# A change to a kernel

A Trainium2 kernel in raw Bass. Each change is traced through the code before it is run; then its result is given, and at the end why.

## The inputs

From the reference program:

~~~python
kernel_name = 'mk_rec_standalone_d1_rec_r8_7a23cd'
~~~

The reference program's inputs, by name, type and shape:

~~~text
r_dense_inputs: float32 [2048, 13]
r_sparse_inputs: int32 [2048, 26]
L0_rec_emb_tables: float32 [26, 12500, 64]
L0_rec_bot_W0: float32 [13, 512]
L0_rec_bot_b0: float32 [512]
L0_rec_bot_g0: float32 [512]
L0_rec_bot_beta0: float32 [512]
L0_rec_bot_W1: float32 [512, 256]
L0_rec_bot_b1: float32 [256]
L0_rec_bot_g1: float32 [256]
L0_rec_bot_beta1: float32 [256]
L0_rec_bot_W2: float32 [256, 64]
L0_rec_bot_b2: float32 [64]
L0_rec_bot_g2: float32 [64]
L0_rec_bot_beta2: float32 [64]
L0_rec_top_W0: float32 [415, 512]
L0_rec_top_b0: float32 [512]
L0_rec_top_g0: float32 [512]
L0_rec_top_beta0: float32 [512]
L0_rec_top_W1: float32 [512, 256]
L0_rec_top_b1: float32 [256]
L0_rec_top_g1: float32 [256]
L0_rec_top_beta1: float32 [256]
L0_rec_top_W2: float32 [256, 1]
L0_rec_top_b2: float32 [1]
L0_rec_top_g2: float32 [1]
L0_rec_top_beta2: float32 [1]
~~~

## The kernel

This version passes the check below.

~~~python
from contextlib import ExitStack
import concourse.bass as bass
from concourse import mybir
F32 = mybir.dt.float32
F32R = mybir.dt.float32r
I32 = mybir.dt.int32
U32 = mybir.dt.uint32
ALU = mybir.AluOpType
ACT = mybir.ActivationFunctionType
P = 128
B = 2048
NF = 26
V = NF + 1
D = 64
VOCAB = 12500
DENSE = 13
H0, H1 = 512, 256
K0, K1 = H0 // P, H1 // P
EPS = 1e-5
QUAD = 32
NQ = P // QUAD
ZC = 7
UNIT = P // 2
PARTS = B // (2 * UNIT)
SLOTS = 3
LOOPS = (PARTS - 1) // SLOTS
LAST = PARTS - 1
LAST_SLOT = LAST % SLOTS
LAST_GROUPS = ((0, 8), (8, 12), (12, 13))
HALF = H0 // 2
TP = NF // 2
GROUP = 4
GROUPS = -(-TP // GROUP)
RX = UNIT // NQ
ZM = NF
CHUNK = 512
CHUNKS = B // CHUNK
CU = CHUNK // UNIT
PW = NF
PARAMS = {}
for _net in ("bot", "top"):
    for _layer, _w in ((0, K0), (1, K1), (2, 1)):
        for _what in ("b", "g", "beta"):
            PARAMS[_net, _what, _layer] = (sum(w for _, w in PARAMS.values()), _w)
PARAMS["top", "W", 2] = (sum(w for _, w in PARAMS.values()), K1)
NPARAM = sum(w for _, w in PARAMS.values())
def group_pairs(g):
    return range(g * GROUP, min((g + 1) * GROUP, TP))
def quadrant_columns(q):
    return min(ZC, NF - ZC * q)
def rec_program(nc, idx, table, dense_t, params, identity, bw0, bw1, bw2, tw0x, twx, tw1, out):
    ctx = ExitStack()
    with ctx:
        def sb(name, shape, dt=F32):
            return ctx.enter_context(nc.sbuf_tensor(name, shape, dt))
        def ps(name, shape):
            return ctx.enter_context(nc.psum_tensor(name, shape, F32))
        def sem(name):
            return ctx.enter_context(nc.semaphore(name))
        idx_raw = sb("idx_raw", [P, PARTS * PW], I32)
        idx_neg = sb("idx_neg", [P, PARTS * PW])
        idx_wrapped = sb("idx_wrapped", [P, PARTS * PW])
        idx_clamped = sb("idx_clamped", [P, (PARTS + SLOTS) * PW])
        table_base = sb("table_base", [P, PW], I32)
        stage = sb("stage", [P, SLOTS, PW], U32)
        emb = sb("emb", [P, SLOTS, TP, 2, D])
        emb_last = emb[:, LAST_SLOT, :, :, :].rearrange("p k h d -> p (k h d)").rearrange(
            "p (h k d) -> p h k d", h=2, k=TP)
        TT = sb("TT", [P, 2, UNIT, V])
        Zs = sb("Zs", [P, ZC, 2 * UNIT])
        pre0 = sb("pre0", [P, 2, HALF])
        x_all = sb("x_all", [P, B])
        h0_block = sb("h0_block", [P, 2, CHUNK])
        h0_part = h0_block[:, 0, :].rearrange("p (k b) -> p k b", k=K0)
        hidden0 = {"hi": sb("hidden0_hi", [P, K0, B], F32R), "lo": sb("hidden0_lo", [P, K0, B], F32R)}
        hidden1 = sb("hidden1", [P, K1, B])
        dense_sb = hidden1[0:DENSE, 0, :]
        par = sb("par", [P, NPARAM])
        ident = sb("ident", [P, P])
        bw0_sb = sb("bw0_sb", [DENSE, H0])
        w1_sb = {"bot": sb("bw1_sb", [P, K0, H1]), "top": sb("tw1_sb", [P, K0, H1])}
        w1_scaled = {"hi": sb("w1_hi", [P, K0, H1], F32R), "lo": sb("w1_lo", [P, K0, H1], F32R)}
        bw2_sb = sb("bw2_sb", [P, K1, 2 * D])
        w2_scaled = sb("w2_scaled", [P, K1, 2 * D])
        tw0_sb = sb("tw0_sb", [P, ZC, H0])
        twx_sb = sb("twx_sb", [P, H0])
        stats = {("bot", 0): sb("stats_b0", [P, K0, CHUNKS, 6]), ("bot", 1): sb("stats_b1", [P, K1, CHUNKS, 6]),
                 ("bot", 2): sb("stats_b2", [P, 1, CHUNKS, 6]), ("top", 0): sb("stats_t0", [P, K0, PARTS, 6]),
                 ("top", 1): sb("stats_t1", [P, K1, CHUNKS, 6])}
        norm = {key: sb("norm_%s%d" % key, [P, 10, K0]) for key in
                [(n, l) for n in ("bot", "top") for l in range(3)]}
        moments = {key: sb("moments_%s%d" % key, [P, K0, 2]) for key in stats}
        bias1 = {"bot": sb("bias1_bot", [P, K1]), "top": sb("bias1_top", [P, K1])}
        bias2 = {"bot": sb("bias2_bot", [P, 1]), "top": sb("bias2_top", [P, 1])}
        shift_w1 = sb("shift_w1", [P, H1])
        shift_w2 = sb("shift_w2", [P, K1])
        tw2_rep = sb("tw2_rep", [P, K1, QUAD])
        ones = sb("ones", [P, P])
        idle_operand = sb("idle_operand", [P, CHUNK], mybir.dt.bfloat16)
        eps_col = sb("eps_col", [P, 1])
        mean_of = sb("mean_of", [P, P])
        logits = sb("logits", [P, CHUNK])
        logit_sum = sb("logit_sum", [P, 1])
        neg_mean = sb("neg_mean", [P, 1])
        logit_sq = sb("logit_sq", [P, CHUNK])
        sq_sum = sb("sq_sum", [P, 1])
        prob = sb("prob", [P, UNIT, CU])
        tr_bank = [ps("tr_bank%d" % k, [P, GROUP * P]) for k in range(2)]
        z_bank = [ps("z_bank%d" % k, [P, 512]) for k in range(2)]
        l0_bank = [ps("l0_bank%d" % k, [P, 512]) for k in range(K0)]
        last_tr_bank = [tr_bank[0], tr_bank[1], z_bank[1]]
        out_bank = [bank[:, :] for bank in l0_bank]
        small = tr_bank[1]
        idx_loaded = sem("idx_loaded")
        bottom_loaded = sem("bottom_loaded")
        bw1_loaded = sem("bw1_loaded")
        ident_loaded = sem("ident_loaded")
        top_loaded = sem("top_loaded")
        base_ready = sem("base_ready")
        idx_step = sem("idx_step")
        cleared = sem("cleared")
        consts_ready = sem("consts_ready")
        slot_open = sem("slot_open")
        part_started = sem("part_started")
        landed = [[sem("landed%d_%d" % (s, g)) for g in range(GROUPS)] for s in range(SLOTS)]
        landed_last = [[sem("landed_last%d_%d" % (h, g)) for g in range(len(LAST_GROUPS))] for h in range(2)]
        transposed = sem("transposed")
        tt_written = sem("tt_written")
        tt_x_written = sem("tt_x_written")
        z_started = sem("z_started")
        z_done = sem("z_done")
        z_taken_v = sem("z_taken_v")
        z_taken_a = sem("z_taken_a")
        l0_done = sem("l0_done")
        l0_relu = sem("l0_relu")
        top0_stats = sem("top0_stats")
        h0_hi = {net: sem("h0_hi_" + net) for net in ("bot", "top")}
        h0_lo = {net: sem("h0_lo_" + net) for net in ("bot", "top")}
        shift_summed = {net: sem("shift_summed_" + net) for net in ("bot", "top")}
        lo_done = {net: sem("lo_done_" + net) for net in ("bot", "top")}
        last_transposed = sem("last_transposed")
        last_tt_v = sem("last_tt_v")
        last_tt_a = sem("last_tt_a")
        last_z_done = sem("last_z_done")
        last_taken_v = sem("last_taken_v")
        last_taken_a = sem("last_taken_a")
        last_l0 = sem("last_l0")
        pre0_a = sem("pre0_a")
        pre0_v = sem("pre0_v")
        last_backs = sem("last_backs")
        h0_lo_last = sem("h0_lo_last")
        last_hi = sem("last_hi")
        last_relu_a = sem("last_relu_a")
        last_relu_v = sem("last_relu_v")
        mm_done = {k: sem("mm_done_%s%d" % k) for k in (("bot", 0), ("bot", 1), ("bot", 2), ("top", 1))}
        relu_done = {k: sem("relu_done_%s%d" % k) for k in mm_done}
        stats_done = {k: sem("stats_done_%s%d" % k) for k in mm_done}
        bn_step = {k: sem("bn_step_%s%d" % k) for k in norm}
        scale_ready = {k: sem("scale_ready_%s%d" % k) for k in norm}
        std_ready = {k: sem("std_ready_%s%d" % k) for k in norm}
        coef_ready = {k: sem("coef_ready_%s%d" % k) for k in norm}
        scaled_v = {k: sem("scaled_v_%s%d" % k) for k in (("bot", 0), ("bot", 1), ("top", 0), ("top", 1))}
        scaled_a = {k: sem("scaled_a_%s%d" % k) for k in (("bot", 0), ("top", 0))}
        fold_done = {k: sem("fold_done_%s%d" % k) for k in scaled_v}
        bias_ready = {k: sem("bias_ready_%s%d" % k) for k in scaled_v}
        x_ready = sem("x_ready")
        logits_done = sem("logits_done")
        logit_summed = sem("logit_summed")
        mean_ready = sem("mean_ready")
        sq_summed = sem("sq_summed")
        mean_done = sem("mean_done")
        sqmean_done = sem("sqmean_done")
        prob_ready = sem("prob_ready")
        stored = sem("stored")
        def p_col(net, what, layer):
            at, width = PARAMS[net, what, layer]
            return par[:, at:at + width]
        def layer_width(net, layer):
            return PARAMS[net, "b", layer][1]
        def take_z(copy, bank, h, quadrants, x0=0, x1=RX):
            for j in quadrants:
                src = bank[QUAD * j:QUAD * j + V, x0 * ZM:x1 * ZM].rearrange("p (x c) -> p x c", c=ZM)
                for q in range(NQ):
                    w = quadrant_columns(q)
                    dst = Zs[QUAD * q:QUAD * q + V, 0:w, :].rearrange(
                        "p c (h x j) -> p h x j c", h=2, j=NQ)[:, h, x0:x1, j, :]
                    last = copy(dst, src[:, :, ZC * q:ZC * q + w])
            return last
        def last_blocks(g):
            k0, k1 = LAST_GROUPS[g]
            return [(k, min(k + 2, k1)) for k in range(k0, k1, 2)]
        def last_tt(copy, h, g, f):
            nb, n0 = len(last_blocks(g)), 2 * LAST_GROUPS[g][0]
            src = last_tr_bank[g][f * D:(f + 1) * D, 0:nb * P].rearrange("p (j e b) -> p j e b", j=nb, e=2)
            if g == len(LAST_GROUPS) - 1:
                return copy(TT[0:D, h, :, n0:n0 + 2].rearrange("p b e -> p e b"), src[:, 0, :, :])
            dst = TT[0:D, h, :, n0:n0 + 4 * nb].rearrange("p b (j n) -> p j n b", n=4)
            return copy(dst[:, :, 2 * f:2 * f + 2, :], src)
        def upper_copies(n):
            return n - n // len(LAST_GROUPS)
        def last_columns(h):
            return slice(LAST * 2 * UNIT + h * UNIT, LAST * 2 * UNIT + (h + 1) * UNIT)
        def act_copy(dst, src):
            return nc.scalar.activation(dst, src, ACT.Copy)
        block = ctx.enter_context(nc.Block())
        @block.sync
        def _(sp):
            sp.dma_start(idx_raw[:, :], idx).then_inc(idx_loaded, 16)
            sp.dma_start(dense_sb[:, :], dense_t).then_inc(bottom_loaded, 16)
            sp.dma_start(bw0_sb[:, :], bw0).then_inc(bottom_loaded, 16)
            sp.dma_start(par[:, :], params).then_inc(bottom_loaded, 16)
            sp.dma_start(w1_sb["bot"][:, :, :], bw1.rearrange("(k p) n -> p k n", p=P)).then_inc(bw1_loaded, 16)
            for dup in range(2):
                sp.dma_start(bw2_sb[:, :, dup * D:(dup + 1) * D],
                             bw2.rearrange("(k p) n -> p k n", p=P)).then_inc(bw1_loaded, 16)
            sp.dma_start(ident[:, :], identity).then_inc(ident_loaded, 16)
            sp.dma_start(tw0_sb[:, :, :], tw0x).then_inc(top_loaded, 16)
            sp.dma_start(twx_sb[:, :], twx).then_inc(top_loaded, 16)
            sp.dma_start(w1_sb["top"][:, :, :], tw1.rearrange("(k p) n -> p k n", p=P)).then_inc(top_loaded, 16)
            sp.wait_ge(prob_ready, 1)
            sp.dma_start(out, prob[0:P:QUAD, :, :].rearrange("p a b -> p (a b)")).then_inc(stored, 16)
            sp.wait_ge(stored, 16)
        @block.gpsimd
        def _(pool):
            for e in range(2):
                pool.iota(table_base[e * UNIT:(e + 1) * UNIT, :], pattern=[[2 * VOCAB, TP], [0, 2]],
                          base=e * VOCAB, channel_multiplier=0).then_inc(base_ready, 1)
            with pool.Fori(0, LOOPS) as it:
                for s in range(SLOTS):
                    pool.wait_ge(slot_open, it * SLOTS + (s + 1))
                    pool.sem_inc(part_started, 1)
                    for k in range(TP):
                        for h in range(2):
                            col = 2 * k + h
                            pool.indirect_dma_start(
                                out=emb[:, s, k, h, :], out_offset=None, in_=table,
                                in_offset=bass.IndirectOffsetOnAxis(ap=stage[:, s, col:col + 1], axis=0),
                            ).then_inc(landed[s][k // GROUP], 16)
            pool.wait_ge(slot_open, PARTS)
            pool.sem_inc(part_started, 1)
            for h in range(2):
                for g, (k0, k1) in enumerate(LAST_GROUPS):
                    for k in range(k0, k1):
                        col = 2 * k + h
                        pool.indirect_dma_start(
                            out=emb_last[:, h, k, :], out_offset=None, in_=table,
                            in_offset=bass.IndirectOffsetOnAxis(ap=stage[:, LAST_SLOT, col:col + 1], axis=0),
                        ).then_inc(landed_last[h][g], 16)
            for n, o in enumerate((0, 2, 1, 3)):
                pool.wait_ge(last_hi, n + 1)
                part = slice(LAST * 2 * UNIT, B)
                pool.tensor_tensor(hidden0["lo"][:, o, part], h0_part[:, o, :], hidden0["hi"][:, o, part],
                                   ALU.subtract).then_inc(h0_lo_last, 1)
        @block.tensor
        def _(pe):
            def keep_clock(n, bank):
                for _ in range(n):
                    nc.tensor.matmul(bank[:, :], idle_operand[:, 0:P], idle_operand[:, :], start=True, stop=True)
            def layer_out(net, layer, k):
                if k >= len(out_bank):
                    pe.wait_ge(relu_done[net, layer], k - len(out_bank) + 1)
                return out_bank[k % len(out_bank)]
            def fold_shift(net, weights, layer, width):
                pe.wait_ge(coef_ready[net, layer], 1)
                shift = norm[net, layer][:, 9, :]
                kn = layer_width(net, layer)
                for o in range(width):
                    for k in range(kn):
                        mm = nc.tensor.matmul(small[:, o:o + 1], weights[:, k, o * P:(o + 1) * P],
                                              shift[:, k:k + 1], start=(k == 0), stop=(k == kn - 1))
                mm.then_inc(fold_done[net, layer], 1)
            def layer1(net):
                order = [(0, scaled_v, 1), (2, scaled_a, 1), (1, scaled_v, 2), (3, scaled_a, 2)]
                pe.wait_ge(h0_lo[net], CHUNKS * K0 if net == "bot" else LAST * K0)
                if net == "top":
                    pe.wait_ge(h0_lo_last, K0)
                for ch in range(CHUNKS):
                    if ch == 1:
                        pe.wait_ge(shift_summed[net], K0)
                        for o in range(K1):
                            fold = nc.tensor.matmul(small[:, o:o + 1], shift_w1[:, o * P:(o + 1) * P],
                                                    ones[:, 0:1], start=True, stop=True)
                        fold.then_inc(fold_done[net, 0], 1)
                    for o in range(K1):
                        bank = layer_out(net, 1, ch * K1 + o)
                        for n, (k, scaled, count) in enumerate(order):
                            if ch == 0 and o == 0:
                                pe.wait_ge(scaled[net, 0], count)
                            for part in ("hi", "lo"):
                                nc.tensor.matmul(bank, w1_scaled["hi"][:, k, o * P:(o + 1) * P],
                                                 hidden0[part][:, k, ch * CHUNK:(ch + 1) * CHUNK],
                                                 start=(n == 0 and part == "hi"), stop=False)
                        for n, (k, _, _) in enumerate(order):
                            if ch == 0 and o == 0:
                                pe.wait_ge(lo_done[net], n + 1)
                            mm = nc.tensor.matmul(bank, w1_scaled["lo"][:, k, o * P:(o + 1) * P],
                                                  hidden0["hi"][:, k, ch * CHUNK:(ch + 1) * CHUNK],
                                                  start=False, stop=(n == K0 - 1))
                        mm.then_inc(mm_done[net, 1], 1)
            pe.wait_ge(bottom_loaded, 48)
            for ch in range(CHUNKS):
                for o in range(K0):
                    bank = layer_out("bot", 0, ch * K0 + o)
                    nc.tensor.matmul(bank, bw0_sb[:, o * P:(o + 1) * P], dense_sb[:, ch * CHUNK:(ch + 1) * CHUNK],
                                     start=True, stop=True).then_inc(mm_done["bot", 0], 1)
            pe.wait_ge(bw1_loaded, 48)
            pe.wait_ge(relu_done["bot", 0], CHUNKS * K0)
            layer1("bot")
            pe.wait_ge(bias_ready["bot", 0], 1)
            fold_shift("bot", bw2_sb, 1, 1)
            pe.wait_ge(scaled_v["bot", 1], 1)
            pe.wait_ge(relu_done["bot", 1], CHUNKS * K1)
            for ch in range(CHUNKS):
                bank = layer_out("bot", 2, ch)
                for k in range(K1):
                    mm = nc.tensor.matmul(bank, w2_scaled[:, k, :], hidden1[:, k, ch * CHUNK:(ch + 1) * CHUNK],
                                          start=(k == 0), stop=(k == K1 - 1))
                mm.then_inc(mm_done["bot", 2], 1)
            pe.wait_ge(bias_ready["bot", 1], 1)
            pe.wait_ge(ident_loaded, 16)
            pe.wait_ge(top_loaded, 48)
            pe.wait_ge(cleared, 1)
            with pe.Fori(0, LOOPS) as it:
                for s in range(SLOTS):
                    i = it * SLOTS + s
                    for g in range(GROUPS):
                        pairs = group_pairs(g)
                        if g == GROUPS - 1:
                            keep_clock(8, z_bank[0])
                        pe.wait_ge(landed[s][g], (it + 1) * (len(pairs) * 2 * 16))
                        if g >= 2:
                            pe.wait_ge(tt_written, i * GROUPS + (g - 1))
                        for c, k in enumerate(pairs):
                            tr = nc.tensor.transpose(tr_bank[g % 2][:, c * P:(c + 1) * P],
                                                     emb[:, s, k, :, :].rearrange("p h d -> p (h d)"),
                                                     ident[:, :])
                        tr.then_inc(transposed, 1)
                    pe.wait_ge(tt_written, (i + 1) * GROUPS)
                    pe.wait_ge(tt_x_written, i + 1)
                    pe.sem_inc(z_started, 1)
                    for h in range(2):
                        bank = z_bank[h]
                        for x in range(RX):
                            for j in range(NQ):
                                one = TT[h * D:(h + 1) * D, 0, x * NQ + j, :]
                                mm = nc.tensor.matmul(bank[QUAD * j:QUAD * j + V, x * ZM:(x + 1) * ZM],
                                                      one, one[:, 1:V], start=True, stop=True)
                        mm.then_inc(z_done, 1)
                    keep_clock(7, tr_bank[0])
                    pe.wait_ge(z_taken_v, (i + 1) * 2)
                    pe.wait_ge(z_taken_a, (i + 1) * 2)
                    for o in range(K0):
                        acc = l0_bank[o][:, 0:2 * UNIT]
                        cols = slice(o * P, (o + 1) * P)
                        nc.tensor.matmul(acc, twx_sb[:, cols], x_all[:, bass.ds(i * (2 * UNIT), 2 * UNIT)],
                                         start=True, stop=False)
                        for c in range(ZC):
                            mm = nc.tensor.matmul(acc, tw0_sb[:, c, cols], Zs[:, c, :],
                                                  start=False, stop=(c == ZC - 1))
                        mm.then_inc(l0_done, 1)
            def last_transposes(h, g):
                pe.wait_ge(landed_last[h][g], (LAST_GROUPS[g][1] - LAST_GROUPS[g][0]) * 16)
                for c, (k, k_end) in enumerate(last_blocks(g)):
                    tr = nc.tensor.transpose(last_tr_bank[g][0:(k_end - k) * D, c * P:(c + 1) * P],
                                             emb_last[:, h, k:k_end, :].rearrange("p k d -> p (k d)"),
                                             ident[:, :])
                tr.then_inc(last_transposed, 1)
            def last_z(h):
                pe.wait_ge(last_tt_v, (h + 1) * len(LAST_GROUPS))
                pe.wait_ge(last_tt_a, upper_copies((h + 1) * len(LAST_GROUPS)))
                pe.wait_ge(tt_x_written, PARTS)
                for y in range(2):
                    for x in range(y * RX // 2, (y + 1) * RX // 2):
                        for j in range(NQ):
                            one = TT[0:D, h, x * NQ + j, :]
                            mm = nc.tensor.matmul(z_bank[y][QUAD * j:QUAD * j + V, x * ZM:(x + 1) * ZM],
                                                  one, one[:, 1:V], start=True, stop=True)
                    mm.then_inc(last_z_done, 1)
            def last_layer0(h, t, columns):
                for c in columns:
                    for f in range(2):
                        acc = l0_bank[t][f * UNIT:(f + 1) * UNIT, 0:P]
                        cols = slice(f * HALF + t * P, f * HALF + (t + 1) * P)
                        if c < 0:
                            mm = nc.tensor.matmul(acc, x_all[:, last_columns(h)], twx_sb[:, cols],
                                                  start=True, stop=False)
                        else:
                            mm = nc.tensor.matmul(acc, Zs[:, c, h * UNIT:(h + 1) * UNIT],
                                                  tw0_sb[:, c, cols], start=False, stop=(c == ZC - 1))
                return mm
            def last_back(h, t, copied, relu):
                pe.wait_ge(copied, h + 1)
                if h > 0:
                    pe.wait_ge(relu, h)
                nc.tensor.transpose(l0_bank[2 + t][:, 0:P], pre0[:, h, t * P:(t + 1) * P],
                                    ident[:, :]).then_inc(last_backs, 1)
            def last_layer0_with_back(h):
                pe.wait_ge(last_taken_v, (h + 1) * 2)
                pe.wait_ge(last_taken_a, (h + 1) * 2)
                last_layer0(h, 0, range(-1, ZC)).then_inc(last_l0, 1)
                last_layer0(h, 1, range(-1, 3))
                last_back(h, 0, pre0_a, last_relu_a)
                last_layer0(h, 1, range(3, ZC)).then_inc(last_l0, 1)
            for g in range(len(LAST_GROUPS)):
                last_transposes(0, g)
            keep_clock(7, z_bank[0])
            last_z(0)
            last_transposes(1, 0)
            keep_clock(2, tr_bank[1])
            pe.wait_ge(l0_relu, LAST * K0)
            last_layer0_with_back(0)
            last_transposes(1, 1)
            last_transposes(1, 2)
            last_back(0, 1, pre0_v, last_relu_v)
            keep_clock(1, z_bank[0])
            last_z(1)
            keep_clock(5, tr_bank[1])
            last_layer0_with_back(1)
            last_back(1, 1, pre0_v, last_relu_v)
            keep_clock(15, z_bank[0])
            layer1("top")
            keep_clock(16, z_bank[0])
            pe.wait_ge(scaled_v["top", 1], 1)
            pe.wait_ge(relu_done["top", 1], CHUNKS * K1)
            for k in range(K1):
                for j in range(CHUNKS):
                    mm = nc.tensor.matmul(out_bank[0][QUAD * j:QUAD * (j + 1), :], tw2_rep[:, k, :],
                                          hidden1[:, k, j * CHUNK:(j + 1) * CHUNK],
                                          start=(k == 0), stop=(k == K1 - 1))
                    if (k, j) == (0, CHUNKS - 1):
                        pe.wait_ge(scaled_v["top", 1], 2)
                        pe.wait_ge(bias_ready["top", 0], 1)
                        for kb in range(K1):
                            fold = nc.tensor.matmul(small[:, 8:9], ones[:, :], shift_w2[:, kb:kb + 1],
                                                    start=(kb == 0), stop=(kb == K1 - 1))
                        fold.then_inc(fold_done["top", 1], 1)
            mm.then_inc(logits_done, 1)
            keep_clock(3, z_bank[0])
            pe.wait_ge(logit_summed, 1)
            nc.tensor.matmul(out_bank[1][:, 0:1], mean_of[:, :], logit_sum[:, :],
                             start=True, stop=True).then_inc(mean_done, 1)
            pe.wait_ge(sq_summed, 1)
            nc.tensor.matmul(out_bank[2][:, 0:1], mean_of[:, :], sq_sum[:, :],
                             start=True, stop=True).then_inc(sqmean_done, 1)
        @block.scalar
        def _(act):
            def relu_blocks(net, layer, blocks, dest, bias):
                for n, (o, ch) in enumerate(blocks):
                    act.wait_ge(mm_done[net, layer], n + 1)
                    nc.scalar.activation(dest[:, o, ch * CHUNK:(ch + 1) * CHUNK], out_bank[n % len(out_bank)],
                                         ACT.Relu, bias=bias[:, o:o + 1]).then_inc(relu_done[net, layer], 1)
            def std(net, layer, var, ready, count):
                act.wait_ge(ready, count)
                nc.scalar.activation(norm[net, layer][:, 1, 0:layer_width(net, layer)], var, ACT.Sqrt,
                                     bias=eps_col[:, :]).then_inc(std_ready[net, layer], 1)
            def layer_std(net, layer):
                std(net, layer, moments[net, layer][:, 0:layer_width(net, layer), 1], bn_step[net, layer], 1)
            def layer1(net):
                layer_std(net, 0)
                act.wait_ge(scale_ready[net, 0], 1)
                for k in range(K0 // 2, K0):
                    nc.scalar.activation(w1_scaled["hi"][:, k, :], w1_sb[net][:, k, :], ACT.Copy,
                                         scale=norm[net, 0][:, 8, k:k + 1]).then_inc(scaled_a[net, 0], 1)
                act.wait_ge(bias_ready[net, 0], 1)
                relu_blocks(net, 1, [(o, ch) for ch in range(CHUNKS) for o in range(K1)], hidden1, bias1[net])
            act.wait_ge(bottom_loaded, 48)
            for n in range(CHUNKS * K0):
                ch, o = divmod(n, K0)
                bank, bias = out_bank[n % len(out_bank)], p_col("bot", "b", 0)[:, o:o + 1]
                act.wait_ge(mm_done["bot", 0], n + 1)
                nc.scalar.activation(hidden0["hi"][:, o, ch * CHUNK:(ch + 1) * CHUNK], bank, ACT.Relu,
                                     bias=bias).then_inc(h0_hi["bot"], 1)
                if n >= 2:
                    act.wait_ge(h0_lo["bot"], n - 1)
                nc.scalar.activation(h0_block[:, n % 2, :], bank, ACT.Relu,
                                     bias=bias).then_inc(relu_done["bot", 0], 1)
            act.wait_ge(bw1_loaded, 48)
            layer1("bot")
            layer_std("bot", 1)
            act.wait_ge(bias_ready["bot", 1], 1)
            relu_blocks("bot", 2, [(0, ch) for ch in range(CHUNKS)], x_all[:, :].rearrange("p (a b) -> p a b", a=1),
                        bias2["bot"])
            layer_std("bot", 2)
            act.wait_ge(coef_ready["bot", 2], 1)
            nc.scalar.activation(x_all[:, :], x_all[:, :], ACT.Identity, scale=norm["bot", 2][:, 8, 0:1],
                                 bias=norm["bot", 2][:, 9, 0:1]).then_inc(x_ready, 1)
            act.wait_ge(x_ready, 1)
            act.wait_ge(cleared, 1)
            with act.Fori(0, LOOPS) as it:
                for s in range(SLOTS):
                    i = it * SLOTS + s
                    for h in range(2):
                        half = slice(h * D, (h + 1) * D)
                        last = nc.scalar.activation(TT[half, 0, :, NF:V].rearrange("p b v -> p (b v)"),
                                                    x_all[half, bass.ds(i * (2 * UNIT) + h * UNIT, UNIT)],
                                                    ACT.Copy)
                    last.then_inc(tt_x_written, 1)
                    for h in range(2):
                        act.wait_ge(z_done, i * 2 + (h + 1))
                        take_z(act_copy, z_bank[h], h, (2, 3)).then_inc(z_taken_a, 1)
                    for o in range(K0):
                        act.wait_ge(l0_done, i * K0 + (o + 1))
                        nc.scalar.activation(h0_part[:, o, :], l0_bank[o][:, 0:2 * UNIT], ACT.Relu,
                                             bias=p_col("top", "b", 0)[:, o:o + 1]).then_inc(h0_hi["top"], 1)
                        nc.scalar.activation(hidden0["hi"][:, o, bass.ds(i * (2 * UNIT), 2 * UNIT)],
                                             l0_bank[o][:, 0:2 * UNIT], ACT.Relu,
                                             bias=p_col("top", "b", 0)[:, o:o + 1]).then_inc(l0_relu, 1)
            for h in range(2):
                last = nc.scalar.activation(TT[0:D, h, :, NF:V].rearrange("p b v -> p (b v)"),
                                            x_all[0:D, last_columns(h)], ACT.Copy)
            last.then_inc(tt_x_written, 1)
            def last_upper(h, g):
                act.wait_ge(last_transposed, h * len(LAST_GROUPS) + g + 1)
                last_tt(act_copy, h, g, 1).then_inc(last_tt_a, 1)
            for h in range(2):
                for g in range(h, len(LAST_GROUPS) - 1):
                    last_upper(h, g)
                for y in range(2):
                    act.wait_ge(last_z_done, h * 2 + y + 1)
                    take_z(act_copy, z_bank[y], h, (2, 3), y * RX // 2, (y + 1) * RX // 2).then_inc(last_taken_a, 1)
                if h == 0:
                    last_upper(1, 0)
                act.wait_ge(last_l0, h * 2 + 1)
                nc.scalar.activation(pre0[:, h, 0:P], l0_bank[0][:, 0:P], ACT.Copy).then_inc(pre0_a, 1)
                act.wait_ge(last_backs, h * 2 + 1)
                for f in range(2):
                    last = nc.scalar.activation(h0_part[:, 2 * f, h * UNIT:(h + 1) * UNIT],
                                                l0_bank[2][:, f * UNIT:(f + 1) * UNIT], ACT.Relu,
                                                bias=p_col("top", "b", 0)[:, 2 * f:2 * f + 1])
                last.then_inc(last_relu_a, 1)
            for o, relu in ((0, last_relu_a), (2, last_relu_a), (1, last_relu_v), (3, last_relu_v)):
                act.wait_ge(relu, 2)
                nc.scalar.activation(hidden0["hi"][:, o, LAST * 2 * UNIT:B], h0_part[:, o, :],
                                     ACT.Copy).then_inc(last_hi, 1)
            act.wait_ge(top_loaded, 48)
            layer1("top")
            layer_std("top", 1)
            act.wait_ge(logits_done, 1)
            act.wait_ge(bias_ready["top", 1], 1)
            nc.scalar.activation(logits[:, :], out_bank[0], ACT.Relu, bias=bias2["top"][:, :],
                                 accum_out=logit_sum[:, :]).then_inc(logit_summed, 1)
            act.wait_ge(logit_summed, 1)
            act.wait_ge(mean_ready, 1)
            nc.scalar.activation(logit_sq[:, :], logits[:, :], ACT.Square, bias=neg_mean[:, :],
                                 accum_out=sq_sum[:, :]).then_inc(sq_summed, 1)
            std("top", 2, out_bank[2][:, 0:1], sqmean_done, 1)
            act.wait_ge(coef_ready["top", 2], 1)
            nc.scalar.activation(prob[:, :, :].rearrange("p b u -> p u b"),
                                 logits[:, :].rearrange("p (u b) -> p u b", u=CU), ACT.Sigmoid,
                                 scale=norm["top", 2][:, 8, 0:1],
                                 bias=norm["top", 2][:, 9, 0:1]).then_inc(prob_ready, 1)
        @block.vector
        def _(dve):
            def chain(semaphore, count):
                done = [count]
                def step(ins):
                    done[0] += 1
                    ins.then_inc(semaphore, 1)
                    dve.wait_ge(semaphore, done[0])
                return step
            def block_stats(net, layer, blocks, src):
                for n, (o, ch) in enumerate(blocks):
                    dve.wait_ge(relu_done[net, layer], n + 1)
                    last = nc.vector.bn_stats(stats[net, layer][:, o, ch, :],
                                              src[:, o, ch * CHUNK:(ch + 1) * CHUNK])
                last.then_inc(stats_done[net, layer], 1)
                dve.wait_ge(stats_done[net, layer], 1)
            def scale_of(net, layer, step):
                v = norm[net, layer]
                w = layer_width(net, layer)
                dve.wait_ge(std_ready[net, layer], 1)
                step(nc.vector.reciprocal(v[:, 2, 0:w], v[:, 1, 0:w]))
                nc.vector.tensor_tensor(v[:, 3, 0:w], v[:, 2, 0:w], p_col(net, "g", layer), ALU.mult)
                step(nc.vector.tensor_tensor(v[:, 4, 0:w], v[:, 2, 0:w], v[:, 2, 0:w], ALU.mult))
                step(nc.vector.scalar_tensor_tensor(out=v[:, 5, 0:w], in0=v[:, 4, 0:w], scalar=-0.5,
                                                    in1=v[:, 0, 0:w], op0=ALU.mult, op1=ALU.mult))
                nc.vector.scalar_tensor_tensor(out=v[:, 8, 0:w], in0=v[:, 5, 0:w], scalar=1.5, in1=v[:, 3, 0:w],
                                               op0=ALU.add, op1=ALU.mult).then_inc(scale_ready[net, layer], 1)
                dve.wait_ge(scale_ready[net, layer], 1)
            def aggregate(net, layer, blocks):
                for k in blocks:
                    last = nc.vector.bn_aggr(moments[net, layer][:, k, :],
                                             stats[net, layer][:, k, :, :].rearrange("p a b -> p (a b)"))
                return last
            def coefficients(net, layer, scale_weights=None, blocks=None):
                v = norm[net, layer]
                w = layer_width(net, layer)
                step = chain(bn_step[net, layer], 0)
                step(aggregate(net, layer, range(w) if blocks is None else blocks))
                mean, var = moments[net, layer][:, 0:w, 0], moments[net, layer][:, 0:w, 1]
                step(nc.vector.tensor_scalar_add(v[:, 0, 0:w], var, EPS))
                scale_of(net, layer, step)
                if scale_weights:
                    scale_weights()
                step(nc.vector.tensor_tensor(v[:, 7, 0:w], v[:, 8, 0:w], mean, ALU.mult))
                nc.vector.tensor_tensor(v[:, 9, 0:w], p_col(net, "beta", layer), v[:, 7, 0:w],
                                        ALU.subtract).then_inc(coef_ready[net, layer], 1)
            def layer1(net, blocks=None):
                def scale_w1():
                    for k in range(K0 // 2):
                        nc.vector.tensor_scalar_mul(w1_scaled["hi"][:, k, :], w1_sb[net][:, k, :],
                                                    norm[net, 0][:, 8, k:k + 1]).then_inc(scaled_v[net, 0], 1)
                    for k, hi, count in ((0, scaled_v, 1), (2, scaled_a, 1), (1, scaled_v, 2), (3, scaled_a, 2)):
                        dve.wait_ge(hi[net, 0], count)
                        nc.vector.scalar_tensor_tensor(
                            out=w1_scaled["lo"][:, k, :], in0=w1_sb[net][:, k, :], scalar=norm[net, 0][:, 8, k:k + 1],
                            in1=w1_scaled["hi"][:, k, :], op0=ALU.mult, op1=ALU.subtract).then_inc(lo_done[net], 1)
                coefficients(net, 0, scale_w1, blocks)
                dve.wait_ge(coef_ready[net, 0], 1)
                step = chain(shift_summed[net], 0)
                shift = norm[net, 0][:, 9, :]
                step(nc.vector.tensor_scalar_mul(shift_w1[:, :], w1_sb[net][:, 0, :], shift[:, 0:1]))
                for k in range(1, K0):
                    step(nc.vector.scalar_tensor_tensor(
                        out=shift_w1[:, :], in0=w1_sb[net][:, k, :], scalar=shift[:, k:k + 1],
                        in1=shift_w1[:, :], op0=ALU.mult, op1=ALU.add))
                dve.wait_ge(fold_done[net, 0], 1)
                nc.vector.tensor_tensor(bias1[net][:, :], small[:, 0:K1], p_col(net, "b", 1),
                                        ALU.add).then_inc(bias_ready[net, 0], 1)
                block_stats(net, 1, [(o, ch) for ch in range(CHUNKS) for o in range(K1)], hidden1)
            def make_rows(step, cols):
                step(nc.vector.tensor_scalar(idx_neg[:, cols], idx_raw[:, cols], 0.0, float(VOCAB),
                                             ALU.is_lt, ALU.mult))
                step(nc.vector.tensor_tensor(idx_wrapped[:, cols], idx_raw[:, cols], idx_neg[:, cols], ALU.add))
                step(nc.vector.tensor_scalar(idx_clamped[:, cols], idx_wrapped[:, cols], 0.0, float(VOCAB - 1),
                                             ALU.max, ALU.min))
            def stage_part(s, cols):
                nc.vector.tensor_tensor(stage[:, s, :], idx_clamped[:, cols], table_base[:, :],
                                        ALU.add).then_inc(slot_open, 1)
            dve.wait_ge(idx_loaded, 16)
            step = chain(idx_step, 0)
            make_rows(step, slice(0, SLOTS * PW))
            dve.wait_ge(base_ready, 2)
            for s in range(SLOTS):
                stage_part(s, slice(s * PW, (s + 1) * PW))
            make_rows(step, slice(SLOTS * PW, PARTS * PW))
            nc.vector.memset(Zs[:, :, :], 0.0).then_inc(cleared, 1)
            nc.vector.memset(idx_clamped[:, PARTS * PW:(PARTS + SLOTS) * PW], 0.0).then_inc(consts_ready, 1)
            nc.vector.memset(idle_operand[:, :], 0.0).then_inc(consts_ready, 1)
            nc.vector.memset(ones[:, :], 1.0).then_inc(consts_ready, 1)
            nc.vector.memset(eps_col[:, :], EPS).then_inc(consts_ready, 1)
            nc.vector.memset(mean_of[:, :], 1.0 / (QUAD * B)).then_inc(consts_ready, 1)
            dve.wait_ge(consts_ready, 5)
            dve.wait_ge(bottom_loaded, 48)
            for n in range(CHUNKS * K0):
                ch, o = divmod(n, K0)
                dve.wait_ge(relu_done["bot", 0], n + 1)
                nc.vector.bn_stats(stats["bot", 0][:, o, ch, :], h0_block[:, n % 2, :])
                dve.wait_ge(h0_hi["bot"], n + 1)
                cols = slice(ch * CHUNK, (ch + 1) * CHUNK)
                nc.vector.tensor_tensor(hidden0["lo"][:, o, cols], h0_block[:, n % 2, :],
                                        hidden0["hi"][:, o, cols], ALU.subtract).then_inc(h0_lo["bot"], 1)
            dve.wait_ge(h0_lo["bot"], CHUNKS * K0)
            dve.wait_ge(bw1_loaded, 48)
            layer1("bot")
            coefficients("bot", 1)
            for k in range(K1):
                last = nc.vector.tensor_scalar_mul(w2_scaled[:, k, :], bw2_sb[:, k, :], norm["bot", 1][:, 8, k:k + 1])
            last.then_inc(scaled_v["bot", 1], 1)
            dve.wait_ge(fold_done["bot", 1], 1)
            nc.vector.tensor_tensor(bias2["bot"][:, :], small[:, 0:1], p_col("bot", "b", 2),
                                    ALU.add).then_inc(bias_ready["bot", 1], 1)
            block_stats("bot", 2, [(0, ch) for ch in range(CHUNKS)], x_all[:, :].rearrange("p (a b) -> p a b", a=1))
            coefficients("bot", 2)
            dve.wait_ge(cleared, 1)
            with dve.Fori(0, LOOPS) as it:
                for s in range(SLOTS):
                    i = it * SLOTS + s
                    for g in range(GROUPS):
                        n0, w = 2 * group_pairs(g)[0], 2 * len(group_pairs(g))
                        dve.wait_ge(transposed, i * GROUPS + (g + 1))
                        nc.vector.tensor_copy(
                            TT[:, 0, :, n0:n0 + w].rearrange("p b n -> p n b"),
                            tr_bank[g % 2][:, 0:w * UNIT].rearrange("p (n b) -> p n b", n=w),
                        ).then_inc(tt_written, 1)
                    stage_part(s, bass.ds((i + SLOTS) * PW, PW))
                    for h in range(2):
                        dve.wait_ge(z_done, i * 2 + (h + 1))
                        take_z(nc.vector.tensor_copy, z_bank[h], h, (0, 1)).then_inc(z_taken_v, 1)
                    for o in range(K0):
                        dve.wait_ge(l0_relu, i * K0 + (o + 1))
                        nc.vector.bn_stats(stats["top", 0][:, o, bass.ds(i, 1), :].rearrange("p a b -> p (a b)"),
                                           h0_part[:, o, :]).then_inc(top0_stats, 1)
                        part = bass.ds(i * (2 * UNIT), 2 * UNIT)
                        nc.vector.tensor_tensor(hidden0["lo"][:, o, part], h0_part[:, o, :],
                                                hidden0["hi"][:, o, part], ALU.subtract).then_inc(h0_lo["top"], 1)
            def last_stats(o):
                nc.vector.bn_stats(stats["top", 0][:, o, LAST, :],
                                   h0_part[:, o, :]).then_inc(top0_stats, 1)
            def last_lower(h, g):
                dve.wait_ge(last_transposed, h * len(LAST_GROUPS) + g + 1)
                last_tt(nc.vector.tensor_copy, h, g, 0).then_inc(last_tt_v, 1)
            def last_take(h):
                for y in range(2):
                    dve.wait_ge(last_z_done, h * 2 + y + 1)
                    take_z(nc.vector.tensor_copy, z_bank[y], h, (0, 1), y * RX // 2,
                           (y + 1) * RX // 2).then_inc(last_taken_v, 1)
            def last_pre0(h):
                dve.wait_ge(last_l0, h * 2 + 2)
                nc.vector.tensor_copy(pre0[:, h, P:HALF], l0_bank[1][:, 0:P]).then_inc(pre0_v, 1)
            def last_relu(h):
                dve.wait_ge(last_backs, h * 2 + 2)
                for f in range(2):
                    o = 2 * f + 1
                    last = nc.vector.tensor_scalar(h0_part[:, o, h * UNIT:(h + 1) * UNIT],
                                                   l0_bank[3][:, f * UNIT:(f + 1) * UNIT],
                                                   p_col("top", "b", 0)[:, o:o + 1], 0.0, ALU.add, ALU.max)
                last.then_inc(last_relu_v, 1)
            for g in range(len(LAST_GROUPS)):
                last_lower(0, g)
            last_take(0)
            last_lower(1, 0)
            last_pre0(0)
            last_lower(1, 1)
            last_lower(1, 2)
            last_relu(0)
            last_take(1)
            dve.wait_ge(last_relu_a, 2)
            last_stats(0)
            last_stats(2)
            last_pre0(1)
            dve.wait_ge(top0_stats, LAST * K0 + 2)
            aggregate("top", 0, (0, 2))
            last_relu(1)
            dve.wait_ge(last_relu_v, 2)
            last_stats(1)
            last_stats(3)
            dve.wait_ge(top0_stats, PARTS * K0)
            layer1("top", (1, 3))
            def scale_w2():
                for k in range(K1):
                    last = nc.vector.tensor_scalar(tw2_rep[:, k, :], ones[:, 0:QUAD],
                                                   p_col("top", "W", 2)[:, k:k + 1],
                                                   norm["top", 1][:, 8, k:k + 1], ALU.mult, ALU.mult)
                last.then_inc(scaled_v["top", 1], 1)
            coefficients("top", 1, scale_w2)
            dve.wait_ge(coef_ready["top", 1], 1)
            nc.vector.tensor_tensor(shift_w2[:, :], norm["top", 1][:, 9, 0:K1], p_col("top", "W", 2),
                                    ALU.mult).then_inc(scaled_v["top", 1], 1)
            dve.wait_ge(fold_done["top", 1], 1)
            nc.vector.tensor_tensor(bias2["top"][:, :], small[:, 8:9], p_col("top", "b", 2),
                                    ALU.add).then_inc(bias_ready["top", 1], 1)
            dve.wait_ge(mean_done, 1)
            nc.vector.tensor_scalar_mul(neg_mean[:, :], out_bank[1][:, 0:1], -1.0).then_inc(mean_ready, 1)
            dve.wait_ge(sqmean_done, 1)
            v = norm["top", 2]
            dve.wait_ge(std_ready["top", 2], 1)
            nc.vector.tensor_scalar_add(v[:, 0, 0:1], out_bank[2][:, 0:1], EPS).then_inc(bn_step["top", 2], 1)
            scale_of("top", 2, chain(bn_step["top", 2], 1))
            nc.vector.tensor_scalar(v[:, 9, 0:1], neg_mean[:, :], v[:, 8, 0:1], p_col("top", "beta", 2),
                                    ALU.mult, ALU.add).then_inc(coef_ready["top", 2], 1)
def kernel(**inputs):
    import numpy as np
    import concourse.bacc as bacc
    from concourse import mybir as mb
    from concourse.bass_utils import run_bass_kernel_spmd as run
    def get(name):
        return np.ascontiguousarray(inputs[name])
    def columns(vec):
        return vec.reshape(-1, P).T
    dense_t = get("r_dense_inputs").reshape(CHUNKS, UNIT, CU, DENSE).transpose(3, 0, 2, 1).reshape(DENSE, B)
    idx = get("r_sparse_inputs").reshape(CHUNKS, UNIT, CU // 2, 2, TP, 2)
    idx = idx.transpose(5, 1, 0, 2, 4, 3).reshape(P, PARTS * PW)
    params = np.zeros((P, NPARAM), np.float32)
    for (net, what, layer), (at, width) in PARAMS.items():
        vec = get("L0_rec_%s_%s%d" % (net, what, layer)).reshape(-1)
        if vec.size < P:
            vec = np.tile(vec, P // vec.size)
        params[:, at:at + width] = columns(vec)
    w0 = get("L0_rec_top_W0")
    twx = np.zeros((P, H0), np.float32)
    twx[0:D] = w0[0:D]
    tw0x = np.zeros((P, ZC, H0), np.float32)
    for row, (n, m) in enumerate(zip(*np.triu_indices(V, k=1))):
        q, c = divmod(m - 1, ZC)
        tw0x[QUAD * q + n, c] = w0[D + row]
    arrays = {
        "idx": np.ascontiguousarray(idx),
        "table": get("L0_rec_emb_tables").reshape(NF * VOCAB, D),
        "dense_t": np.ascontiguousarray(dense_t),
        "params": params,
        "identity": np.eye(P, dtype=np.float32),
        "bw0": get("L0_rec_bot_W0"), "bw1": get("L0_rec_bot_W1"), "bw2": get("L0_rec_bot_W2"),
        "tw0x": tw0x, "twx": twx, "tw1": get("L0_rec_top_W1"),
    }
    nc = bacc.Bacc("TRN2", target_bir_lowering=False, num_devices=1)
    args = [nc.dram_tensor(k, a.shape, mb.dt.from_np(a.dtype), kind="ExternalInput").ap() for k, a in arrays.items()]
    out = nc.dram_tensor("out", (CHUNKS, CHUNK), mb.dt.float32, kind="ExternalOutput").ap()
    rec_program(nc, *args, out)
    result = run(nc, [arrays], core_ids=[0])
    return result.results[0]["out"].reshape(B, 1)
~~~

## The check

Each version is built for the chip and then run in the instruction-level simulator with its race detector on. The run must end, and the outputs must be finite and agree with the reference within bounds. A version can fail by a data race, a semaphore race, a deadlock, NaN or inf, wrong values, a read of memory that it has not written, or a refusal by the build. The simulator fills memory that was never written with NaN and refuses most reads of bytes that still belong to an earlier tile.

## Change 1, to the kernel above

~~~diff
--- before.py
+++ after.py
@@ -37,6 +37,8 @@
 CHUNKS = B // CHUNK
 CU = CHUNK // UNIT
 PW = NF
+FIRST_COLS = slice(0, SLOTS * PW)
+LATER_COLS = slice(SLOTS * PW, PARTS * PW)
 PARAMS = {}
 for _net in ("bot", "top"):
     for _layer, _w in ((0, K0), (1, K1), (2, 1)):
@@ -111,6 +113,7 @@
         last_tr_bank = [tr_bank[0], tr_bank[1], z_bank[1]]
         out_bank = [bank[:, :] for bank in l0_bank]
         small = tr_bank[1]
+        first_idx_loaded = sem("first_idx_loaded")
         idx_loaded = sem("idx_loaded")
         bottom_loaded = sem("bottom_loaded")
         bw1_loaded = sem("bw1_loaded")
@@ -205,7 +208,8 @@
         block = ctx.enter_context(nc.Block())
         @block.sync
         def _(sp):
-            sp.dma_start(idx_raw[:, :], idx).then_inc(idx_loaded, 16)
+            sp.dma_start(idx_raw[:, FIRST_COLS], idx[:, FIRST_COLS]).then_inc(first_idx_loaded, 16)
+            sp.dma_start(idx_raw[:, LATER_COLS], idx[:, LATER_COLS]).then_inc(idx_loaded, 16)
             sp.dma_start(dense_sb[:, :], dense_t).then_inc(bottom_loaded, 16)
             sp.dma_start(bw0_sb[:, :], bw0).then_inc(bottom_loaded, 16)
             sp.dma_start(par[:, :], params).then_inc(bottom_loaded, 16)
@@ -325,8 +329,6 @@
                     i = it * SLOTS + s
                     for g in range(GROUPS):
                         pairs = group_pairs(g)
-                        if g == GROUPS - 1:
-                            keep_clock(8, z_bank[0])
                         pe.wait_ge(landed[s][g], (it + 1) * (len(pairs) * 2 * 16))
                         if g >= 2:
                             pe.wait_ge(tt_written, i * GROUPS + (g - 1))
@@ -627,13 +629,14 @@
             def stage_part(s, cols):
                 nc.vector.tensor_tensor(stage[:, s, :], idx_clamped[:, cols], table_base[:, :],
                                         ALU.add).then_inc(slot_open, 1)
-            dve.wait_ge(idx_loaded, 16)
+            dve.wait_ge(first_idx_loaded, 16)
             step = chain(idx_step, 0)
-            make_rows(step, slice(0, SLOTS * PW))
+            make_rows(step, FIRST_COLS)
             dve.wait_ge(base_ready, 2)
             for s in range(SLOTS):
                 stage_part(s, slice(s * PW, (s + 1) * PW))
-            make_rows(step, slice(SLOTS * PW, PARTS * PW))
+            dve.wait_ge(idx_loaded, 16)
+            make_rows(step, LATER_COLS)
             nc.vector.memset(Zs[:, :, :], 0.0).then_inc(cleared, 1)
             nc.vector.memset(idx_clamped[:, PARTS * PW:(PARTS + SLOTS) * PW], 0.0).then_inc(consts_ready, 1)
             nc.vector.memset(idle_operand[:, :], 0.0).then_inc(consts_ready, 1)
~~~

### Trace

1. The diff, hunk by hunk.
   - Constants: `FIRST_COLS` and `LATER_COLS` are new module-level slices built from `SLOTS`, `PW` and `PARTS`.
   - Semaphores: `first_idx_loaded` is added before `idx_loaded`.
   - Sync queue: one load of `idx_raw` becomes two, over two column ranges, each with its own semaphore and an increment of 16.
   - Tensor loop: `keep_clock(8, z_bank[0])`, run at `g == GROUPS - 1`, is removed. It touched `z_bank[0]` and read `idle_operand`.
   - Vector queue: the first wait is on `first_idx_loaded`, and a wait on `idx_loaded` is placed before the second `make_rows`.

2. Numbers. `PARTS` = 2048/128 = 16, `SLOTS` = 3, `PW` = 26, `LOOPS` = 5, `LAST` = 15, `TP` = 13, `GROUPS` = 4 with 4, 4, 4 and 1 pairs. `FIRST_COLS` is 0:78 and `LATER_COLS` is 78:416. `idx_raw` has 416 columns, and the host builds `idx` as `reshape(P, PARTS * PW)`, so [128, 416]. Both names use constants defined above them, `PARTS` and `SLOTS` included. The ranges meet at 78 without gap or overlap.

3. Are the new loads legal? Each goes from a DRAM view [128, 78] or [128, 338] of int32 to an SBUF view of the same shape. Partitions come from dim 0, the last dim is contiguous, rows are 312 and 1352 bytes, and the SBUF start is byte 0 or byte 312 within the row, a multiple of 4. The descriptor count is a handful per engine, far from 65,535. A 312-byte run is below the line-rate size, which costs time only.

4. Can either wait be met by the wrong bytes? The Trainium skill's DMA page says completion is not FIFO per issuing engine and that only the full 16 means all data landed. If both loads shared one semaphore, a wait for 16 could be met by a mixture. Here `.then_inc(first_idx_loaded, 16)` and `.then_inc(idx_loaded, 16)` go to separate semaphores, and each has exactly one incrementer. `wait_ge(first_idx_loaded, 16)` therefore proves columns 0 to 77, and `wait_ge(idx_loaded, 16)` proves 78 to 415, in whichever order they land.

5. Every reader of `idx_raw` has to be found. It is read only in `make_rows`: in the `tensor_scalar` that writes `idx_neg` and the `tensor_tensor` that writes `idx_wrapped`. The first call, `make_rows(step, FIRST_COLS)`, reads columns 0:78 after the first wait. The second, `make_rows(step, LATER_COLS)`, reads 78:416 and follows `dve.wait_ge(idx_loaded, 16)` on the same queue. No read of a column precedes its load.

6. The chain on `idx_step`. Each `step` increments it and waits for the running count: 1, 2, 3 in the first call, and 4, 5, 6 in the second, since the same `step` closure is passed. The inserted wait does not touch that count. `stage_part(s, ...)` for s = 0, 1, 2 reads `idx_clamped` columns 0:26, 26:52 and 52:78, all written before count 3 was waited on. `table_base` is covered by `wait_ge(base_ready, 2)`. The three initial `slot_open` increments come ahead of the new wait, which lets the gathers start earlier.

7. Does starting gathers earlier hurt? The Pool queue waits `slot_open >= it * SLOTS + (s + 1)`: 1, 2, 3 on the first trip. Its gathers read `stage[:, s, ...]` and write `emb[:, s, ...]`, neither touched by the second `make_rows`. The next write to slot s of `stage` is in the vector loop, after `wait_ge(transposed, i * GROUPS + 4)`. That count needs the tensor queue to have passed `landed[s][g]` for all four groups, so all 26 gathers of that slot have finished. The loop reads `idx_clamped` at `(i + 3) * 26`: 78:104 for i = 0, from the second `make_rows`; 390:416 for i = 12; and 416:468 for i = 13, 14, from the zero memset. `idx_step` and `consts_ready` waits close both.

8. Could the added wait deadlock? The sync queue issues the two loads first, with no wait ahead of them. Later vector work, including `cleared`, merely begins after the second load. Nothing that load needs depends on the vector queue. No cycle forms.

9. The removed matmuls: did anything need their zeros in `z_bank[0]`? They overwrote all 128 rows and 512 columns. Afterwards, for h = 0, the z matmuls write rows 32j to 32j+26 and columns `x * ZM` to `(x + 1) * ZM`, x = 0..15, hence columns 0:416. `take_z` reads `bank[QUAD * j:QUAD * j + V, x0 * ZM:x1 * ZM]`, exactly those 27 rows and 416 columns. Rows 27 to 31 of each quadrant and columns 416:512 are never read. No reader depends on the zeros.

10. Did the accumulation bits depend on them? A `start=True` matmul clears the bits of its bank and quadrant and overwrites its own output. Every z matmul is a lone `start=True, stop=True`, so no partial sum stands open and nothing inherits from the removed ones.

11. Did the removed lines carry an order? `keep_clock` has no wait and no increment, so no count loses a term. The two waits beside it stay: at i = 0, g = 3, `landed[s][3] >= 32`, then `tt_written >= 2`, meaning the group-1 copy out of `tr_bank[1]` is done. Group 2 waits for 1, the group-0 copy. At part 7 (it = 2, s = 1), g = 3 waits `landed >= 96` and `tt_written >= 30`. At part 14 it waits 160 and 58. Groups 0 and 1 rest on the previous part's `tt_written >= (i + 1) * GROUPS`.

12. Is z-bank reuse still held? Part i+1's z matmuls follow part i's `wait_ge(z_taken_v, (i + 1) * 2)` and the same for `z_taken_a`, on the tensor queue. At i = 14 both need 30, so both readers have emptied the banks before the tail's `keep_clock(7, z_bank[0])` and the transposes into `z_bank[1]`. The remaining loop filler, into `tr_bank[0]`, comes after `tt_written >= (i + 1) * GROUPS`, with its bank already copied.

13. Who orders `idle_operand` for the fillers that stay? Its memset precedes `wait_ge(consts_ready, 5)` on the vector queue. The tensor queue waits `bias_ready["bot", 1]`, produced after that point, before the loop. The read is ordered.

14. Semaphore space: counting the declarations gives about 120, now 121, against the 256 on the core, of which some are reserved. SBUF and PSUM do not grow.

15. Weighing. The riskiest new access is the second `make_rows` reading `idx_raw[:, 78:416]`; `dve.wait_ge(idx_loaded, 16)`, on a semaphore fed by that load alone, closes it. The removal took away only dummy writes that nothing read or waited for. The forecast is a pass with the same values as before.

Verdict before the run: it passes the check (chance of passing: 96 in 100).

### Result

The version passed the check.

## Why change 1 passed

A near version failed with a semaphore race:

~~~text
SemaphoreRace: DVE (I-2088) waits for semaphore $100 idx_loaded >= 16, which can be met by SP (I-52) (incremented it to 16) and also by SP (I-53) (incremented it to 32): on hardware the wait may pass after either.
~~~

From that version to this one:

~~~diff
--- before.py
+++ after.py
@@ -114,4 +114,5 @@
         out_bank = [bank[:, :] for bank in l0_bank]
         small = tr_bank[1]
+        first_idx_loaded = sem("first_idx_loaded")
         idx_loaded = sem("idx_loaded")
         bottom_loaded = sem("bottom_loaded")
@@ -208,6 +209,6 @@
         @block.sync
         def _(sp):
-            for cols in (FIRST_COLS, LATER_COLS):
-                sp.dma_start(idx_raw[:, cols], idx[:, cols]).then_inc(idx_loaded, 16)
+            sp.dma_start(idx_raw[:, FIRST_COLS], idx[:, FIRST_COLS]).then_inc(first_idx_loaded, 16)
+            sp.dma_start(idx_raw[:, LATER_COLS], idx[:, LATER_COLS]).then_inc(idx_loaded, 16)
             sp.dma_start(dense_sb[:, :], dense_t).then_inc(bottom_loaded, 16)
             sp.dma_start(bw0_sb[:, :], bw0).then_inc(bottom_loaded, 16)
@@ -629,5 +630,5 @@
                 nc.vector.tensor_tensor(stage[:, s, :], idx_clamped[:, cols], table_base[:, :],
                                         ALU.add).then_inc(slot_open, 1)
-            dve.wait_ge(idx_loaded, 16)
+            dve.wait_ge(first_idx_loaded, 16)
             step = chain(idx_step, 0)
             make_rows(step, FIRST_COLS)
@@ -635,5 +636,5 @@
             for s in range(SLOTS):
                 stage_part(s, slice(s * PW, (s + 1) * PW))
-            dve.wait_ge(idx_loaded, 32)
+            dve.wait_ge(idx_loaded, 16)
             make_rows(step, LATER_COLS)
             nc.vector.memset(Zs[:, :, :], 0.0).then_inc(cleared, 1)
~~~

The riskiest place is the split index load. `make_rows(step, FIRST_COLS)` and `make_rows(step, LATER_COLS)` read columns 0:78 and 78:416 of `idx_raw`, filled by two loads in flight together.

In the near version both loads did `.then_inc(idx_loaded, 16)`, and the vector queue waited for 16, then 32. Its message says the wait `idx_loaded >= 16` can be met by SP (I-52) and also by SP (I-53). The second load could therefore release the reader of the first load's columns.

This version gives the first load `.then_inc(first_idx_loaded, 16)` and waits with `dve.wait_ge(first_idx_loaded, 16)`. Each semaphore then has one incrementer, and each wait for 16 proves exactly the columns read after it.

The rule is the message's. The Trainium skill's DMA page gives the chip's side: with two DMAs in flight on one semaphore, the later one's early engine completions can fill the earlier one's count. The near version was not run on a chip.

The removed `keep_clock(8, z_bank[0])` held no wait or increment. Its output was read by nobody: `take_z` reads only the 27 rows per quadrant and 416 columns that the `start=True` z matmuls overwrite.

The trace in hindsight. The forecast was right. Step 4 decided it: it asked what a shared semaphore would allow and closed it with one incrementer for each of `first_idx_loaded` and `idx_loaded`, which is the fault the near version's message names. Step 5 tied the two column ranges to the waits, and steps 9 to 12 closed the removed matmuls. The recount agrees: 78 and 338 columns, 312 and 1352 bytes; at part 7 `landed` 96 and `tt_written` 30, at part 14 160 and 58; `z_taken` 30; semaphores 120, now 121.

The result settles, for the simulator, that neither the earlier gathers nor the missing filler disturbs order or values.

To carry over. When one DMA load is split in two, with both halves in flight together, so that a reader can start on the first half, check that each half has its own semaphore, because a wait at the first count on a shared one can be met by the other half.
